# Layer-0 context LayerNorm statistics spread over several attention steps on the vector engine, with the context high-half cast moved to match

A Trainium2 kernel in raw Bass, reviewed for correctness before it was run.

## The reference

~~~python
import numpy as np
import jax
import jax.numpy as jnp
def _softmax(x, axis=-1):
    return jax.nn.softmax(x, axis=axis)
def _gelu(x):
    return jax.nn.gelu(x, approximate=True)
def _silu(x):
    return jax.nn.silu(x)
def _sigmoid(x):
    return jax.nn.sigmoid(x)
def _layernorm(x, axis=-1, eps=1e-05):
    m = jnp.mean(x, axis=axis, keepdims=True)
    v = jnp.var(x, axis=axis, keepdims=True)
    return (x - m) / jnp.sqrt(v + eps)
def _scatter_add(tgt, idx, src, axis=0):
    return tgt.at[idx].add(src)
def _segment_sum(src, seg, n):
    return jax.ops.segment_sum(src, seg, n)
kernel_name = 'mk_flamingo_gated_d2_seqx_r8_3b3645'
def setup_inputs(seed: int=0):
    np.random.seed(seed)
    _w = jnp.asarray
    def _rec_inputs():
        import jax
        import jax.numpy as jnp
        _rk = jax.random.key(seed)
        x = 0.0002279 + 0.9999 * jax.random.normal(jax.random.fold_in(_rk, 1), (16, 100, 128), jnp.float32)
        _lenS = 100 - jax.random.randint(jax.random.fold_in(_rk, 7), (16,), 0, max(1, 100 // 4) + 1, jnp.int32)
        _lenS2 = 1444 - jax.random.randint(jax.random.fold_in(_rk, 8), (16,), 0, max(1, 1444 // 4) + 1, jnp.int32)
        _ctx_1024P = jax.random.normal(jax.random.fold_in(_rk, 11), (16, 16, 128), jnp.float32)
        _ctx_1024c = jax.random.dirichlet(jax.random.fold_in(_rk, 511), 0.3 * jnp.ones((16,), jnp.float32), (16, 1444))
        _ctx_1024t = jnp.einsum('bsk,bkd->bsd', _ctx_1024c, _ctx_1024P)
        _ctx_1024t = _ctx_1024t * jax.lax.rsqrt(jnp.mean(jnp.square(_ctx_1024t)) + 1e-12) * 0.953939
        ctx_1024 = -0.000125008 + 0.999885 * (_ctx_1024t + 0.3 * jax.random.normal(jax.random.fold_in(_rk, 611), (16, 1444, 128), jnp.float32))
        _g = jax.random.normal(jax.random.fold_in(_rk, 9001), (2, 2), jnp.float32)
        _g = jnp.sign(_g) * jnp.maximum(jnp.abs(_g), 1.0) + (_g == 0) * 1.0
        g_xattn = _g[0]
        g_ffn = _g[1]
        return (x, ctx_1024, g_xattn, g_ffn)
    x, ctx_1024, g_xattn, g_ffn = _rec_inputs()
    def _L0_xattn_setup():
        import jax, jax.numpy as jnp
        import numpy as np
        DIM = 128
        HEADS = 8
        DIM_HEAD = 64
        INNER = HEADS * DIM_HEAD
        EPS = 1e-05
        def layernorm(x, w, b):
            mu = jnp.mean(x, axis=-1, keepdims=True)
            var = jnp.var(x, axis=-1, keepdims=True)
            return (x - mu) * jax.lax.rsqrt(var + EPS) * w + b
        key = jax.random.key(seed)
        ks = jax.random.split(key, 7)
        b, n_media, n_lat = (16, 256, 64)
        x = jax.random.normal(ks[0], (b, n_media, DIM), dtype=jnp.float32)
        latents = jax.random.normal(ks[1], (b, n_lat, DIM), dtype=jnp.float32)
        ln_m_w = jnp.ones((DIM,), jnp.float32)
        ln_m_b = jnp.zeros((DIM,), jnp.float32)
        ln_l_w = jnp.ones((DIM,), jnp.float32)
        ln_l_b = jnp.zeros((DIM,), jnp.float32)
        Wq = jax.random.normal(ks[2], (DIM, INNER), dtype=jnp.float32) * DIM ** (-0.5)
        Wkv = jax.random.normal(ks[3], (DIM, 2 * INNER), dtype=jnp.float32) * DIM ** (-0.5)
        Wout = jax.random.normal(ks[4], (INNER, DIM), dtype=jnp.float32) * INNER ** (-0.5)
        return {'x': x, 'latents': latents, 'ln_m_w': ln_m_w, 'ln_m_b': ln_m_b, 'ln_l_w': ln_l_w, 'ln_l_b': ln_l_b, 'Wq': Wq, 'Wkv': Wkv, 'Wout': Wout}
    _L0_xattn_all = _L0_xattn_setup()
    _L0_xattn_in = {k: v for k, v in _L0_xattn_all.items() if k in ('ln_m_w', 'ln_m_b', 'ln_l_w', 'ln_l_b', 'Wq', 'Wkv', 'Wout')}
    del _L0_xattn_all
    def _L0_ffn_setup():
        import jax, jax.numpy as jnp
        import numpy as np
        D_MODEL = 128
        key = jax.random.key(seed)
        k_x, k_w, k_a1, k_a2 = jax.random.split(key, 4)
        x = jax.random.normal(k_x, (4, 256, D_MODEL), dtype=jnp.float32)
        weight = jax.random.normal(k_w, (D_MODEL, D_MODEL), dtype=jnp.float32) * 0.02
        aux_weight1 = jax.random.normal(k_a1, (D_MODEL, D_MODEL), dtype=jnp.float32) * 0.02
        aux_weight2 = jax.random.normal(k_a2, (D_MODEL, D_MODEL), dtype=jnp.float32) * 0.02
        bias = jnp.zeros((D_MODEL,), dtype=jnp.float32)
        return {'x': x, 'weight': weight, 'aux_weight1': aux_weight1, 'aux_weight2': aux_weight2, 'bias': bias}
    _L0_ffn_all = _L0_ffn_setup()
    _L0_ffn_in = {k: v for k, v in _L0_ffn_all.items() if k in ('weight', 'aux_weight1', 'aux_weight2', 'bias')}
    del _L0_ffn_all
    def _L1_xattn_setup():
        import jax, jax.numpy as jnp
        import numpy as np
        B, NQ, NK = (4, 256, 256)
        QDIM = CDIM = 128
        H, DH = (16, 64)
        SCALE = DH ** (-0.5)
        WSTD = 0.02
        key = jax.random.key(seed)
        ks = jax.random.split(key, 6)
        inner = H * DH
        return {'x': jax.random.normal(ks[0], (B, NQ, QDIM), dtype=jnp.float32), 'context': jax.random.normal(ks[1], (B, NK, CDIM), dtype=jnp.float32), 'Wq': jax.random.normal(ks[2], (inner, QDIM), dtype=jnp.float32) * WSTD, 'Wk': jax.random.normal(ks[3], (inner, CDIM), dtype=jnp.float32) * WSTD, 'Wv': jax.random.normal(ks[4], (inner, CDIM), dtype=jnp.float32) * WSTD, 'Wo': jax.random.normal(ks[5], (QDIM, inner), dtype=jnp.float32) * WSTD, 'bo': jnp.zeros((QDIM,), dtype=jnp.float32)}
    _L1_xattn_all = _L1_xattn_setup()
    _L1_xattn_in = {k: v for k, v in _L1_xattn_all.items() if k in ('Wq', 'Wk', 'Wv', 'Wo', 'bo')}
    del _L1_xattn_all
    def _L1_ffn_setup():
        import jax, jax.numpy as jnp
        import numpy as np
        EPS = float(jnp.finfo(jnp.float32).eps)
        TOP_K = 2
        def rmsnorm(x, w):
            return x * jax.lax.rsqrt(jnp.mean(x * x, axis=-1, keepdims=True) + EPS) * w
        B, T, D_IN, D_MODEL, D_FF, D_OUT, E = (8, 128, 128, 128, 512, 128, 8)
        STD = 0.02
        key = jax.random.key(seed)
        ks = jax.random.split(key, 8)
        return {'s': jax.random.normal(ks[0], (B, T, D_IN), dtype=jnp.float32), 'W_in': STD * jax.random.normal(ks[1], (D_MODEL, D_IN), dtype=jnp.float32), 'in_norm_w': jnp.ones((D_MODEL,), dtype=jnp.float32), 'Wr': STD * jax.random.normal(ks[2], (E, D_MODEL), dtype=jnp.float32), 'expert_bias': jnp.zeros((E,), dtype=jnp.float32), 'Wg': STD * jax.random.normal(ks[3], (E, D_FF, D_MODEL), dtype=jnp.float32), 'Wu': STD * jax.random.normal(ks[4], (E, D_FF, D_MODEL), dtype=jnp.float32), 'Wd': STD * jax.random.normal(ks[5], (E, D_MODEL, D_FF), dtype=jnp.float32), 'enorm_w': jnp.ones((E, D_MODEL), dtype=jnp.float32), 'out_norm_w': jnp.ones((D_MODEL,), dtype=jnp.float32), 'W_out': STD * jax.random.normal(ks[6], (D_OUT, D_MODEL), dtype=jnp.float32)}
    _L1_ffn_all = _L1_ffn_setup()
    _L1_ffn_in = {k: v for k, v in _L1_ffn_all.items() if k in ('W_in', 'in_norm_w', 'Wr', 'expert_bias', 'Wg', 'Wu', 'Wd', 'enorm_w', 'out_norm_w', 'W_out')}
    del _L1_ffn_all
    return {'x': x, 'ctx_1024': ctx_1024, 'g_xattn': g_xattn, 'g_ffn': g_ffn, 'L0_xattn_ln_m_w': _L0_xattn_in['ln_m_w'], 'L0_xattn_ln_m_b': _L0_xattn_in['ln_m_b'], 'L0_xattn_ln_l_w': _L0_xattn_in['ln_l_w'], 'L0_xattn_ln_l_b': _L0_xattn_in['ln_l_b'], 'L0_xattn_Wq': _L0_xattn_in['Wq'], 'L0_xattn_Wkv': _L0_xattn_in['Wkv'], 'L0_xattn_Wout': _L0_xattn_in['Wout'], 'L0_ffn_weight': _L0_ffn_in['weight'], 'L0_ffn_aux_weight1': _L0_ffn_in['aux_weight1'], 'L0_ffn_aux_weight2': _L0_ffn_in['aux_weight2'], 'L0_ffn_bias': _L0_ffn_in['bias'], 'L1_xattn_Wq': _L1_xattn_in['Wq'], 'L1_xattn_Wk': _L1_xattn_in['Wk'], 'L1_xattn_Wv': _L1_xattn_in['Wv'], 'L1_xattn_Wo': _L1_xattn_in['Wo'], 'L1_xattn_bo': _L1_xattn_in['bo'], 'L1_ffn_W_in': _L1_ffn_in['W_in'], 'L1_ffn_in_norm_w': _L1_ffn_in['in_norm_w'], 'L1_ffn_Wr': _L1_ffn_in['Wr'], 'L1_ffn_expert_bias': _L1_ffn_in['expert_bias'], 'L1_ffn_Wg': _L1_ffn_in['Wg'], 'L1_ffn_Wu': _L1_ffn_in['Wu'], 'L1_ffn_Wd': _L1_ffn_in['Wd'], 'L1_ffn_enorm_w': _L1_ffn_in['enorm_w'], 'L1_ffn_out_norm_w': _L1_ffn_in['out_norm_w'], 'L1_ffn_W_out': _L1_ffn_in['W_out']}
def reference(x, ctx_1024, g_xattn, g_ffn, L0_xattn_ln_m_w, L0_xattn_ln_m_b, L0_xattn_ln_l_w, L0_xattn_ln_l_b, L0_xattn_Wq, L0_xattn_Wkv, L0_xattn_Wout, L0_ffn_weight, L0_ffn_aux_weight1, L0_ffn_aux_weight2, L0_ffn_bias, L1_xattn_Wq, L1_xattn_Wk, L1_xattn_Wv, L1_xattn_Wo, L1_xattn_bo, L1_ffn_W_in, L1_ffn_in_norm_w, L1_ffn_Wr, L1_ffn_expert_bias, L1_ffn_Wg, L1_ffn_Wu, L1_ffn_Wd, L1_ffn_enorm_w, L1_ffn_out_norm_w, L1_ffn_W_out):
    import jax
    import jax.numpy as jnp
    def _L0_xattn_ref(x, latents, ln_m_w, ln_m_b, ln_l_w, ln_l_b, Wq, Wkv, Wout):
        import jax, jax.numpy as jnp
        import numpy as np
        DIM = 128
        HEADS = 8
        DIM_HEAD = 64
        INNER = HEADS * DIM_HEAD
        EPS = 1e-05
        def layernorm(x, w, b):
            mu = jnp.mean(x, axis=-1, keepdims=True)
            var = jnp.var(x, axis=-1, keepdims=True)
            return (x - mu) * jax.lax.rsqrt(var + EPS) * w + b
        scale = DIM_HEAD ** (-0.5)
        xn = layernorm(x, ln_m_w, ln_m_b)
        ln = layernorm(latents, ln_l_w, ln_l_b)
        b = xn.shape[0]
        q = ln @ Wq
        kv_input = jnp.concatenate([xn, ln], axis=-2)
        kv = kv_input @ Wkv
        k, v = jnp.split(kv, 2, axis=-1)
        def to_heads(t):
            return t.reshape(b, t.shape[1], HEADS, DIM_HEAD).transpose(0, 2, 1, 3)
        q, k, v = (to_heads(q) * scale, to_heads(k), to_heads(v))
        sim = jnp.einsum('bhid,bhjd->bhij', q, k)
        attn = jax.nn.softmax(sim, axis=-1)
        out = jnp.einsum('bhij,bhjd->bhid', attn, v)
        out = out.transpose(0, 2, 1, 3).reshape(b, out.shape[2], INNER)
        return out @ Wout
    def _L0_ffn_ref(x, weight, aux_weight1, aux_weight2, bias):
        import jax, jax.numpy as jnp
        import numpy as np
        D_MODEL = 128
        h = jnp.einsum('btc,cd->btd', x, weight)
        h = jnp.einsum('btc,cd->btd', h, aux_weight1)
        h = jnp.einsum('btc,cd->btd', h, aux_weight2)
        return jnp.tanh(h + bias)
    def _L1_xattn_ref(x, context, Wq, Wk, Wv, Wo, bo):
        import jax, jax.numpy as jnp
        import numpy as np
        B, NQ, NK = (4, 256, 256)
        QDIM = CDIM = 128
        H, DH = (16, 64)
        SCALE = DH ** (-0.5)
        WSTD = 0.02
        b, nq, _ = x.shape
        nk = context.shape[1]
        q = (x @ Wq.T).reshape(b, nq, H, DH)
        k = (context @ Wk.T).reshape(b, nk, H, DH)
        v = (context @ Wv.T).reshape(b, nk, H, DH)
        sim = jnp.einsum('bihd,bjhd->bhij', q, k) * SCALE
        attn = jax.nn.softmax(sim, axis=-1)
        out = jnp.einsum('bhij,bjhd->bihd', attn, v).reshape(b, nq, H * DH)
        return out @ Wo.T + bo
    def _L1_ffn_ref(s, W_in, in_norm_w, Wr, expert_bias, Wg, Wu, Wd, enorm_w, out_norm_w, W_out):
        import jax, jax.numpy as jnp
        import numpy as np
        EPS = float(jnp.finfo(jnp.float32).eps)
        TOP_K = 2
        def rmsnorm(x, w):
            return x * jax.lax.rsqrt(jnp.mean(x * x, axis=-1, keepdims=True) + EPS) * w
        B, T, _ = s.shape
        x = s.reshape(B * T, -1)
        h = rmsnorm(x @ W_in.T, in_norm_w)
        logits = h @ Wr.T
        _, idx = jax.lax.top_k(logits + expert_bias, TOP_K)
        sel = jnp.take_along_axis(logits, idx, axis=-1)
        g_topk = jax.nn.softmax(sel, axis=-1)
        N = logits.shape[0]
        gates = jnp.zeros_like(logits).at[jnp.arange(N)[:, None], idx].set(g_topk)
        out = jnp.zeros_like(h)
        for e in range(Wg.shape[0]):
            gate = jax.nn.silu(h @ Wg[e].T)
            up = h @ Wu[e].T
            oe = rmsnorm(gate * up @ Wd[e].T, enorm_w[e])
            out = out + gates[:, e:e + 1] * oe
        s_hat = rmsnorm(out, out_norm_w) @ W_out.T
        return s_hat.reshape(B, T, -1)
    x = x + jnp.tanh(g_xattn[0]) * _L0_xattn_ref(ctx_1024, _layernorm(x, axis=-1), L0_xattn_ln_m_w, L0_xattn_ln_m_b, L0_xattn_ln_l_w, L0_xattn_ln_l_b, L0_xattn_Wq, L0_xattn_Wkv, L0_xattn_Wout)
    x = x + jnp.tanh(g_ffn[0]) * _L0_ffn_ref(_layernorm(x, axis=-1), L0_ffn_weight, L0_ffn_aux_weight1, L0_ffn_aux_weight2, L0_ffn_bias)
    x = x + jnp.tanh(g_xattn[1]) * _L1_xattn_ref(_layernorm(x, axis=-1), ctx_1024, L1_xattn_Wq, L1_xattn_Wk, L1_xattn_Wv, L1_xattn_Wo, L1_xattn_bo)
    x = x + jnp.tanh(g_ffn[1]) * _L1_ffn_ref(_layernorm(x, axis=-1), L1_ffn_W_in, L1_ffn_in_norm_w, L1_ffn_Wr, L1_ffn_expert_bias, L1_ffn_Wg, L1_ffn_Wu, L1_ffn_Wd, L1_ffn_enorm_w, L1_ffn_out_norm_w, L1_ffn_W_out)
    return x
_drawn_inputs = setup_inputs
def setup_inputs(seed=0):
    import zlib
    import numpy as np
    out = dict(_drawn_inputs(seed))
    spreads = {'g_ffn': (-1.0, 0.6),
     'L0_xattn_ln_m_w': (1.0, 0.2),
     'L0_xattn_ln_m_b': (0.0, 0.1),
     'L0_xattn_ln_l_w': (1.0, 0.2),
     'L0_xattn_ln_l_b': (0.0, 0.28),
     'L0_ffn_bias': (0.0, 0.1),
     'L1_xattn_bo': (0.0, 0.1),
     'L1_ffn_in_norm_w': (1.0, 0.2),
     'L1_ffn_expert_bias': (0.0, 0.1),
     'L1_ffn_enorm_w': (1.0, 0.2),
     'L1_ffn_out_norm_w': (1.0, 0.2)}
    factors = {'L0_ffn_weight': 3.673,
     'L0_ffn_aux_weight1': 3.247,
     'L0_ffn_aux_weight2': 3.595,
     'L1_xattn_Wq': 8.0,
     'L1_xattn_Wk': 7.9}
    for name, (base, spread) in spreads.items():
        noise = np.random.default_rng([zlib.crc32(name.encode()), seed]).standard_normal(out[name].shape)
        drawn = base * np.exp(spread * noise) if base else spread * noise
        out[name] = jnp.asarray(drawn.astype(out[name].dtype))
    for name, factor in factors.items():
        out[name] = (out[name] * factor).astype(out[name].dtype)
    return out
~~~

## The kernel before

This version passed the check below.

Parts that the change does not touch are left out, as marked.

~~~python
from contextlib import ExitStack
import concourse.bass as bass
from concourse import mybir
F32 = mybir.dt.float32
F16 = mybir.dt.float16
ALU = mybir.AluOpType
ACT = mybir.ActivationFunctionType
AX = mybir.AxisListType
P = 128
B, NQ, C = 16, 100, 128
NK = 1444
KT = (NK + P - 1) // P
KLAST = NK - (KT - 1) * P
CH = NK // 4
DH = 64
LN_EPS = 1e-5
RMS_EPS = 1.1920928955078125e-07
E, FF = 8, 512
FT = FF // P
WSCALE = 256.0
GROUP = 4
class Layer:
    def __init__(self, index, heads, with_latents):
        self.index = index
        self.heads = heads
        self.lat = with_latents
        self.T = (heads * NQ + P - 1) // P
        self.N = 2 * self.T
        self.KT = KT + (1 if with_latents else 0)
        self.groups = (self.KT + GROUP - 1) // GROUP
        self.qgroups = heads // GROUP
        self.early = 3
        self.maxes = 3 if with_latents else 2
        self.sums = 2 if with_latents else 1
        self.values_at = 3 if with_latents else 2
        first_q, first_x = (1, 4) if with_latents else (4, 8)
        self.sched = [[] for _ in range(self.N + 3)]
        for n in range(self.N + 3):
            self.sched[n].append(("Z", 0 if 3 <= n < self.T + 3 else 1, (n - 3) % self.T))
            if n % self.T == 3 and n < self.N:
                self.sched[n].append(("O", 1 - n // self.T, n // self.T))
            if n < self.N:
                t, into = n % self.T, 1 - n // self.T
                if first_q <= t < first_q + self.qgroups:
                    self.sched[n].append(("Q", into, t - first_q))
                if first_x <= t < first_x + 3:
                    self.sched[n].append(("X", into, t - first_x))
        self.sched[self.N + 2].append(("O", 1, 2))
        self.prologue = [("Q", 0, k) for k in range(self.qgroups)] + [("X", 0, k) for k in range(3)]
        self.flat = [s for step in self.sched[:self.N] for s in step]
        self.tail = [s for step in self.sched[self.N:] for s in step]
L0 = Layer(0, 8, True)
L1 = Layer(1, 16, False)
LOOPS = B // 2
class Count:
    def __init__(self, per0, per1, extra=0, credit=0):
        self.per = (per0, per1)
        self.base = (credit, credit + per0 * (LOOPS * L0.N + extra))
    def at(self, layer, i, n, k=0):
        per = self.per[layer.index]
        return i * (per * layer.N) + (self.base[layer.index] + per * n + k)
def flamingo_kernel(nc, a):
    ctx = ExitStack()
    with ctx:
        def sb(name, shape, dt=F32):
            return ctx.enter_context(nc.sbuf_tensor(name, shape, dt))
        def sem(name):
            return ctx.enter_context(nc.semaphore(name))
        x = sb("x", [P, B + 1, C])
        xq = sb("xq", [P, B + 1, C])
        xqT = sb("xqT", [P, (B + 1) * NQ])
        tmp = sb("tmp", [P, B, C])
        raw = sb("raw", [P, 2, KT, C])
        Xhi = sb("Xhi", [P, 2, KT + 1, C], F16)
        Xlo = sb("Xlo", [P, 2, KT + 1, C], F16)
        KW = (KT + 1) * P
        XThi = sb("XThi", [P, 2, KW], F16)
        XTlo = sb("XTlo", [P, 2, KW], F16)
        QW = L1.T * P
        QThi = sb("QThi", [P, 2, QW], F16)
        QTlo = sb("QTlo", [P, 2, QW], F16)
        prob = sb("prob", [P, 2, KW])
        PThi = sb("PThi", [P, 2, KW], F16)
        PTlo = sb("PTlo", [P, 2, KW], F16)
        Zs = sb("Zs", [P, 2, C])
        ZT = sb("ZT", [P, 2, QW])
        Amat = sb("Amat", [P, L0.heads + L1.heads, C])
        Mmat = sb("Mmat", [P, L0.heads + L1.heads, C])
        ident = sb("ident", [P, P])
        mx = sb("mx", [P, 2, 4])
        negm = sb("negm", [P, 2])
        lsum = sb("lsum", [P, 2, 4])
        lall = sb("lall", [P, 2])
        rinv = sb("rinv", [P, 2])
        stat6 = sb("stat6", [P, KT, 6])
        mv = sb("mv", [P, KT, 2])
        rstd_k = sb("rstd_k", [P, KT])
        nmean_k = sb("nmean_k", [P, KT])
        lnmw = sb("lnmw", [P, C])
        lnmb = sb("lnmb", [P, C])
# ... lines 101 to 125 left out
        LATC = slice(KT * P, KT * P + NQ)
        wraw = sb("wraw", [P, 48, C])
        wT = sb("wT", [P, 20, C])
        score = ctx.enter_context(nc.psum_tensor("score", [P, 4, 512], F32))
        turn = ctx.enter_context(nc.psum_tensor("turn", [P, 2, 512], F32))
        vbank = ctx.enter_context(nc.psum_tensor("vbank", [P, 512], F32))
        side = ctx.enter_context(nc.psum_tensor("side", [P, 512], F32))
        S = {n: sem(n) for n in """waited down_copied null_ready score_copied var_ready rstd_ready ms_ready coef_ready acc_ready act_ready ahi_ready alo_ready coef_step ctx_in0 ctx_in1 down_ready dve_chain
# ... lines 134 to 136 left out
            pt_hi pt_lo rinv_ready route_exp route_ready scaled score_ready sil_ready
            small_done small_ready sq_ready stat_step stats_ready sum_ready token_mm
            turned v_ready values_done values_hi w_hi w_lo w_turned weights_in x_final
            x_in xq_ready z_scaled zeros_ready""".split()}
# ... lines 141 to 150 left out
        class PieceCount:
# ... lines 152 to 160 left out
            def at(self, layer, i, m):
                done = sum(s[0] in self.kinds for s in (layer.flat + layer.tail)[:m])
                return i * self.loop[layer.index] + (self.start[layer.index] + self.pro[layer.index] + done)
        every = PieceCount("ZOQX")
        split = PieceCount("QX")
        def operands_complete(layer, par):
            last = [m for m, s in enumerate(layer.flat) if s[0] in "QX" and s[1] == par]
            return max(last) + 1
        PREPARED = B + 1
        def prepared(layer, i, ahead, per=1):
            return i * (2 * per) + (PREPARED * layer.index + ahead + 1) * per
        def loaded(layer, i, ahead):
            if ahead % 2:
                return i * 32 + (LOOPS * layer.index + 1) * 32
            return i * 32 + ((LOOPS + 1) * layer.index + ahead // 2 + 1) * 32
        GLUE = B // GROUP
        CHUNKS, UNITS = 8, 8 * FT
        PARAMS, WEIGHTS = 12, 13
# ... lines 179 to 194 left out
        FOLD = fold_groups()
        FOLDS = len(FOLD)
# ... lines 197 to 200 left out
        def _(sp):
# ... lines 202 to 225 left out
            def load(src, par):
                full = src[0:(KT - 1) * P, :].rearrange("(t p) c -> p t c", p=P)
                sp.dma_start(raw[:, par, 0:KT - 1, :], full).then_inc(S[f"ctx_in{par}"], 16)
                sp.dma_start(raw[:KLAST, par, KT - 1, :], src[(KT - 1) * P:NK, :]).then_inc(S[f"ctx_in{par}"], 16)
            c = a["ctx_1024"]
            sp.wait_ge(S["zeros_ready"], 1)
            for L in (L0, L1):
                if L is L1:
                    sp.wait_ge(S["values_done"], prepared(L0, LOOPS - 1, 2))
                    sp.wait_ge(S["piece_done"], every.at(L0, LOOPS - 1, len(L0.flat + L0.tail)))
                load(c[0], 0)
                load(c[1], 1)
                with sp.Fori(0, LOOPS - 1) as i:
                    for par in range(2):
                        sp.wait_ge(S["values_done"], prepared(L, i, par))
                        sp.sem_inc(S["waited"], 1)
                        m = operands_complete(L, 1) if par else 0
                        sp.wait_ge(S["piece_done"], every.at(L, i, m))
                        sp.sem_inc(S["waited"], 1)
                        load(c[bass.ds(2 * i + 2 + par, 1), :, :].rearrange("a k c -> (a k) c"), par)
                sp.wait_ge(S["values_done"], prepared(L, LOOPS - 1, 0))
                sp.wait_ge(S["piece_done"], every.at(L, LOOPS - 1, 0))
                load(c[0], 0)
# ... lines 249 to 269 left out
        def _(pool):
# ... lines 271 to 275 left out
            for par in range(2):
                nc.gpsimd.memset(raw[:, par, KT - 1, :], 0.0)
                nc.gpsimd.memset(Xhi[:, par, KT, :], 0.0)
                nc.gpsimd.memset(Xlo[:, par, KT, :], 0.0)
# ... lines 280 to 288 left out
            def prepare(L, i, ahead, bq):
                par = ahead % 2
                X = raw[:, par, :, :]
                done = prepared(L, i, ahead)
                if L.lat:
                    pool.wait_ge(S["stats_ready"], done)
                    nc.gpsimd.tensor_tensor(rstd_k[:, :], var_k[:, :], minus_half[:, 0:KT], ALU.pow).then_inc(S["scaled"], 1)
                    pool.wait_ge(S["scaled"], prepared(L, i, ahead, 3) - 2)
                    pool.sem_inc(S["waited"], 1)
                    for t in range(KT):
                        last = nc.gpsimd.tensor_scalar(raw[:, par, t, :], raw[:, par, t, :], nmean_k[:, t:t + 1],
                                                       rstd_k[:, t:t + 1], ALU.add, ALU.mult)
                    last.then_inc(S["scaled"], 1)
                    pool.wait_ge(S["scaled"], prepared(L, i, ahead, 3) - 1)
                    nc.gpsimd.tensor_tensor(X, X, lnmw[:, :].unsqueeze(1).to_broadcast([P, KT, C]),
                                            ALU.mult).then_inc(S["scaled"], 1)
                    pool.wait_ge(S["scaled"], prepared(L, i, ahead, 3))
                    nc.gpsimd.tensor_tensor(X, X, lnmb[:, :].unsqueeze(1).to_broadcast([P, KT, C]),
                                            ALU.add).then_inc(S["normed"], 1)
                    pool.wait_ge(S["normed"], done)
                pool.wait_ge(S["values_hi"], done)
                last = nc.gpsimd.tensor_tensor(Xlo[:, par, 0:KT, :], X, Xhi[:, par, 0:KT, :], ALU.subtract)
                if L.lat:
                    nc.gpsimd.tensor_tensor(Xlo[:NQ, par, KT, :],
                                            xq[:NQ, bass.ds(bq, 1), :].rearrange("p a c -> p (a c)"),
# ... lines 314 to 325 left out
            for L in (L0, L1):
                if L is L1:
                    power(3)
                    power(4)
                if L.lat:
                    pool.wait_ge(S["glue_T_done"], GLUE)
                prepare(L, 0, 0, 0)
# ... lines 333 to 337 left out
            with pool.Fori(0, E // 2) as i:
                for J in range(CHUNKS + 2):
                    for f in range(FT):
                        if J < CHUNKS:
                            u = J * FT + f
                            pool.wait_ge(S["ahi_ready"], i * UNITS + u + 1)
                            nc.gpsimd.tensor_tensor(alo[:, J % 2, f, :], actf[:, u % 2, :], ahi[:, J % 2, f, :],
                                                    ALU.subtract).then_inc(S["alo_ready"], 1)
                        if J >= 2 and f == 2:
                            d = J % 2
                            pool.wait_ge(S["ms_ready"], i * CHUNKS + J - 1)
# ... lines 349 to 352 left out
        def _(pe):
# ... lines 354 to 358 left out
            for n, group in enumerate(FOLD):
# ... lines 360 to 363 left out
                for s, (l, r) in enumerate(members):
                    o = score[:, n % 4, s * P:(s + 1) * P]
                    last = tr(o, l, ident[:, :]) if r is None else mm(o, l, r, start=True, stop=True)
                last.then_inc(S["fold_ready"], 1)
            for s, m in enumerate((0, 3, 4)):
# ... lines 369 to 386 left out
            def attention(L):
                A0 = 0 if L.lat else L0.heads
                def piece(i, idx, kind, par, k, bq):
                    pe.wait_ge(S["piece_done"], idx)
                    if kind == "Q":
                        for s in range(GROUP):
                            last = mm(side[:, s * NQ:(s + 1) * NQ], Amat[:, A0 + k * GROUP + s, :],
                                      xqT[:, bass.ds(bq * NQ, NQ)] if i is not None else xqT[:, 0:NQ],
                                      start=True, stop=True)
                    elif kind == "X":
                        for s in range(GROUP):
                            last = tr(side[:, s * P:(s + 1) * P], raw[:, par, k * GROUP + s, :], ident[:, :])
                    elif kind == "Z":
                        last = tr(side[:, 0:P], Zs[:, k, :], ident[:, :])
                    else:
                        for h in range(L.heads):
                            last = mm(side[:NQ, 0:C], ZT[:, par, h * NQ:(h + 1) * NQ], Mmat[:, A0 + h, :],
                                      start=(h == 0), stop=(h == L.heads - 1))
                    last.then_inc(S["piece_ready"], 1)
                for m, (kind, par, k) in enumerate(L.prologue):
                    if kind == "X":
                        if L.lat:
                            pe.wait_ge(S["normed"], prepared(L, 0, 0))
                        else:
                            pe.wait_ge(S["ctx_in0"], loaded(L, 0, 0))
                    piece(None, every.prologue(L, m), kind, par, k, 0)
                def scores(i, n, c):
                    bp, t = n // L.T, n % L.T
                    if t == 0 and c == 0:
                        m = operands_complete(L, 1) if bp else 0
                        pe.wait_ge(S["piece_done"], every.at(L, i, m))
                        pe.wait_ge(S["values_done"], prepared(L, i, bp))
                    if c % 2 == 0:
                        pe.wait_ge(S["score_copied"], copied_c.at(L, i, n - 1, c // 2 + 1))
                    qh, ql = (w[:, bp, t * P:(t + 1) * P] for w in (QThi, QTlo))
                    parts = [(slice(0, CH), slice(c * CH, (c + 1) * CH))]
                    if L.lat and c == 3:
                        parts.append((slice(CH, CH + NQ), LATC))
                    for o, s in parts:
# ... lines 426 to 451 left out
                def step(i, n, m):
                    cuts = [range(0, 4), range(4, 9), range(9, L.KT)]
                    early = L.early
                    for c in range(4):
                        if n < L.N:
                            scores(i, n, c)
                        if n <= L.N and c % 2:
                            turn_group(i, n, c // 2)
                        if c == 1:
# ... lines 461 to 467 left out
                    for kind, par, k in L.sched[n][1:]:
                        m += 1
                        if kind == "X":
                            if L.lat:
                                pe.wait_ge(S["normed"], prepared(L, i, 2 - par))
                            else:
                                pe.wait_ge(S[f"ctx_in{par}"], loaded(L, i, 2 - par))
                        piece(i, every.at(L, i, m), kind, par, k, 2 * i + (2 - par) if kind == "Q" else None)
                    if n <= L.N + 1:
                        values(i, n, cuts[1])
# ... lines 478 to 521 left out
            with pe.Fori(0, E // 2) as i:
                for J in range(CHUNKS + 1):
                    for f in range(FT):
# ... lines 525 to 537 left out
                        if J >= 1:
# ... lines 539 to 551 left out
                            if s == GROUP - 1:
                                last.then_inc(S["down_ready"], 1)
                    if J < CHUNKS and J % 4 < 3:
                        ep, k = J // 4, J % 4
                        turn_weights(1 - ep, k, i * 6 + 3 * (ep + 1) + k, (i + 1 + ep) * 48)
# ... lines 557 to 560 left out
        def _(act):
# ... lines 562 to 586 left out
            def attention(L):
                def split_hi(kind, par, k, value):
                    act.wait_ge(S["piece_ready"], value)
                    if kind == "Q":
                        fn(QThi[:, par, qcols(k)], side[:, 0:GROUP * NQ], ACT.Copy).then_inc(S["piece_hi"], 1)
                    else:
                        cols = slice(k * GROUP * P, (k + 1) * GROUP * P)
                        fn(XThi[:, par, cols], side[:, :], ACT.Copy).then_inc(S["piece_hi"], 1)
                def values_hi(i, ahead, bq):
                    par = ahead % 2
                    if L.lat:
                        act.wait_ge(S["normed"], prepared(L, i, ahead))
                        fn(Xhi[:NQ, par, KT, :], xq[:NQ, bass.ds(bq, 1), :].rearrange("p a c -> p (a c)"), ACT.Copy)
                        fn(XThi[:, par, LATC], xqT[:, bass.ds(bq * NQ, NQ)], ACT.Copy)
                    else:
                        act.wait_ge(S[f"ctx_in{par}"], loaded(L, i, ahead))
                    fn(Xhi[:, par, 0:KT, :], raw[:, par, :, :], ACT.Copy).then_inc(S["values_hi"], 1)
                act.wait_ge(S["zeros_ready"], 1)
                for m, (kind, par, k) in enumerate(L.prologue):
# ... lines 606 to 608 left out
                def step(i, n, m):
# ... lines 610 to 632 left out
                    if n <= L.N + 1:
                        act.wait_ge(S["v_ready"], v_c.at(L, i, n, 1))
                        act.wait_ge(S["rinv_ready"], rinv_c.at(L, i, n))
                        fn(Zs[:, n % 2, :], vbank[:, 0:C], ACT.Copy, scale=rinv[:, n % 2:n % 2 + 1]).then_inc(S["z_scaled"], 1)
                    if n < L.N and n % L.T == L.values_at:
                        ahead = n // L.T + 1
                        values_hi(i, ahead, 2 * i + ahead)
                    return m
                with act.Fori(0, LOOPS) as i:
# ... lines 642 to 665 left out
            with act.Fori(0, E // 2) as i:
                for J in range(CHUNKS + 2):
                    for f in range(FT):
# ... lines 669 to 673 left out
                        if J >= 2 and f < 2:
                            D = J - 2
                            if f == 0:
                                act.wait_ge(S["down_ready"], i * CHUNKS + D + 3)
                                act.wait_ge(S["acc_ready"], i * CHUNKS + D + 1)
                                fn(dsb[:NQ, D % 2, :, :], turn[:NQ, D % 2, :].rearrange("p (s c) -> p s c", c=C),
                                   ACT.Copy).then_inc(S["down_copied"], 1)
                                act.wait_ge(S["down_copied"], i * CHUNKS + D + 3)
                            for s in (2 * f, 2 * f + 1):
                                last = fn(sqs[:NQ, D % 2, s, :], dsb[:NQ, D % 2, s, :], ACT.Square,
                                          scale=1.0 / WSCALE ** 2, accum_out=ssq[:NQ, D % 2, s:s + 1])
                            if f == 1:
                                last.then_inc(S["sq_ready"], 1)
                    if J < CHUNKS and J % 4 < 3:
                        ep, k = J // 4, J % 4
                        weights_hi(1 - ep, k, i * 6 + 3 * (ep + 1) + k + 1)
            glue_copies(5)
        @block.vector
        def _(dve):
            v = nc.vector
            chain, norms = [0], [0]
            def link(ins):
                chain[0] += 1
                ins.then_inc(S["dve_chain"], 1)
                dve.wait_ge(S["dve_chain"], chain[0])
            dve.sem_inc(S["pt_lo"], 2)
            dve.sem_inc(S["score_copied"], 2)
            dve.sem_inc(S["rinv_ready"], 1)
            dve.sem_inc(S["act_ready"], 2)
            dve.sem_inc(S["acc_ready"], 2)
            def wide(stat):
                return stat.unsqueeze(2).to_broadcast([NQ, B, C])
            def over(vec):
                return vec.unsqueeze(1).to_broadcast([NQ, B, C])
            def norm(src, dst, eps, mean=True, ready=None):
                s0, s1, s2 = (small[:NQ, k, :] for k in range(3))
                if mean:
                    link(v.reduce_sum(s0, src, AX.X))
                    link(v.tensor_scalar(s1, s0, 1.0 / C, None, ALU.mult))
                    link(v.tensor_tensor(dst, src, wide(s1), ALU.subtract))
                    src = dst
                link(v.tensor_tensor(tmp[:NQ, :, :], src, src, ALU.mult))
                link(v.reduce_sum(s0, tmp[:NQ, :, :], AX.X))
                v.tensor_scalar(s1, s0, 1.0 / C, eps, ALU.mult, ALU.add).then_inc(S["var_ready"], 1)
                norms[0] += 1
                dve.wait_ge(S["rstd_ready"], norms[0])
                last = v.tensor_tensor(dst, src, wide(s2), ALU.mult)
                link(last) if ready is None else last.then_inc(ready, 1)
            v.memset(prob[:, 1, 0:NK], 0.0)
            v.memset(Xhi[:, 1, 0:KT, :], 0.0)
            v.memset(Xlo[:, 1, 0:KT, :], 0.0)
            v.memset(PThi[:, 0, :], 0.0)
            v.memset(PTlo[:, 0, :], 0.0)
            v.memset(ZT[:, 1, :], 0.0)
            v.memset(Zs[:, :, :], 0.0)
            v.memset(x[:, 0, :], 0.0)
            v.memset(rinv[:, :], 1.0)
            v.memset(lsum[:, :, :], 1.0).then_inc(S["null_ready"], 1)
            xv, xn = x[:NQ, 1:, :], xq[:NQ, 0:B, :]
            dve.wait_ge(S["zeros_ready"], 1)
            dve.wait_ge(S["x_in"], 16)
            norm(xv, xn, LN_EPS)
            norm(xn, xn, LN_EPS)
            dve.wait_ge(S["params_in"], 16 * PARAMS)
            link(v.tensor_tensor(xn, xn, over(lnlw[:NQ, :]), ALU.mult))
            v.tensor_tensor(xn, xn, over(lnlb[:NQ, :]), ALU.add).then_inc(S["xq_ready"], 1)
            dve.wait_ge(S["gates_tanh"], 1)
            link(v.tensor_scalar(obias[:, :], obias[:, :], gt[:, 1:2], None, ALU.mult))
            def attention(L):
                def stats(i, ahead):
                    par, done = ahead % 2, prepared(L, i, ahead)
                    dve.wait_ge(S[f"ctx_in{par}"], loaded(L, i, ahead))
                    for t in range(KT):
                        last = v.bn_stats(stat6[:, t, :], raw[:, par, t, :])
                    last.then_inc(S["stat_step"], 1)
                    dve.wait_ge(S["stat_step"], prepared(L, i, ahead, 2) - 1)
                    dve.sem_inc(S["waited"], 1)
                    for t in range(KT):
                        last = v.bn_aggr(mv[:, t, :], stat6[:, t, :])
                    last.then_inc(S["stat_step"], 1)
                    dve.wait_ge(S["stat_step"], prepared(L, i, ahead, 2))
                    dve.wait_ge(S["normed"], done - 1)
                    v.tensor_scalar(nmean_k[:, :], mv[:, :, 0], -1.0, None, ALU.mult)
                    v.tensor_scalar(var_k[:, :], mv[:, :, 1], LN_EPS, None, ALU.add).then_inc(S["stats_ready"], 1)
                def split_lo(kind, par, k, value):
                    dve.wait_ge(S["piece_hi"], value)
                    if kind == "Q":
                        v.tensor_tensor(QTlo[:, par, qcols(k)], side[:, 0:GROUP * NQ], QThi[:, par, qcols(k)],
                                        ALU.subtract).then_inc(S["piece_done"], 1)
                    else:
                        cols = slice(k * GROUP * P, (k + 1) * GROUP * P)
                        v.tensor_tensor(XTlo[:, par, cols], side[:, :], XThi[:, par, cols],
                                        ALU.subtract).then_inc(S["piece_done"], 1)
                if L.lat:
                    stats(0, 0)
                for m, (kind, par, k) in enumerate(L.prologue):
                    split_lo(kind, par, k, split.prologue(L, m) + 1)
                def copy_max(n, banks, cols, part):
                    out = prob[:, n % 2, cols]
                    if len(banks.shape) == 3:
                        out = out.rearrange("p (b c) -> p b c", b=2)
                    return v.tensor_scalar(out, banks, 1.0, None, ALU.mult, ALU.max, accum_out=mx[:, n % 2, part:part + 1])
                def pt_lo(i, n, k):
                    dve.wait_ge(S["pt_hi"], pthi_c.at(L, i, n, k + 1))
                    w = min(GROUP, L.KT - k * GROUP) * P
                    out = slice(k * GROUP * P, k * GROUP * P + w)
                    v.tensor_tensor(PTlo[:, (n - 1) % 2, out], turn[:, (n * L.groups + k) % 2, 0:w],
                                    PThi[:, (n - 1) % 2, out], ALU.subtract).then_inc(S["pt_lo"], 1)
                def step(i, n, m):
                    p, q = n % 2, (n - 1) % 2
                    if n < L.N:
                        dve.wait_ge(S["score_ready"], score_c.at(L, i, n, 1))
                        copy_max(n, score[:, 0:2, 0:CH], slice(0, 2 * CH), 0).then_inc(S["score_copied"], 1)
                    _, par, k = L.sched[n][0]
                    dve.wait_ge(S["piece_ready"], every.at(L, i, m) + 1)
                    v.tensor_copy(ZT[:, par, k * P:(k + 1) * P], side[:, 0:P]).then_inc(S["piece_done"], 1)
                    if n <= L.N:
                        pt_lo(i, n, 0)
                    if n < L.N:
                        dve.wait_ge(S["score_ready"], score_c.at(L, i, n, 2))
                        last = copy_max(n, score[:, 2:4, 0:CH], slice(2 * CH, NK), 1)
                        if L.lat:
                            last = copy_max(n, score[:, 3, CH:CH + NQ], LATC, 2)
                        last.then_inc(S["score_copied"], 1)
                        dve.wait_ge(S["score_copied"], copied_c.at(L, i, n, 2))
                        v.reduce_max(negm[:, p:p + 1], mx[:, p, 0:L.maxes], AX.X, negate=True).then_inc(S["negm_ready"], 1)
                    if n <= L.N:
                        for k in range(1, L.early):
                            pt_lo(i, n, k)
                    for kind, par, k in L.sched[n][1:]:
                        m += 1
                        if kind in "QX":
                            split_lo(kind, par, k, split.at(L, i, m) + 1)
                        else:
                            dve.wait_ge(S["piece_ready"], every.at(L, i, m) + 1)
                            xb = x[:NQ, bass.ds(2 * i + k, 1), :].rearrange("p a c -> p (a c)")
                            v.tensor_tensor(xb, side[:NQ, 0:C], xb, ALU.add).then_inc(S["piece_done"], 1)
                    if n <= L.N:
                        dve.wait_ge(S["z_scaled"], z_c.at(L, i, n))
                        dve.wait_ge(S["exp_done"], exp_c.at(L, i, n))
                        src = lsum[:, q, 0:1]
                        if L.sums > 1:
                            v.tensor_tensor(lall[:, q:q + 1], lsum[:, q, 0:1], lsum[:, q, 1:2], ALU.add).then_inc(S["sum_ready"], 1)
                            dve.wait_ge(S["sum_ready"], i * L.N + (n + 1))
                            src = lall[:, q:q + 1]
                        v.reciprocal(rinv[:, q:q + 1], src).then_inc(S["rinv_ready"], 1)
                        for k in range(L.early, L.groups):
                            pt_lo(i, n, k)
                    if L.lat and n < L.N and n % L.T == 0:
                        stats(i, n // L.T + 1)
                    return m + 1
                with dve.Fori(0, LOOPS) as i:
                    m = 0
                    for n in range(L.N):
                        m = step(i, n, m)
                for n in range(L.N, L.N + 3):
                    m = step(LOOPS - 1, n, m)
            attention(L0)
            dve.wait_ge(S["piece_done"], every.at(L0, LOOPS - 1, len(L0.flat + L0.tail)))
            dve.wait_ge(S["values_done"], prepared(L0, LOOPS - 1, 2))
            norm(xv, xn, LN_EPS, ready=S["xq_ready"])
            for k in range(GLUE):
                part = tmp[:NQ, k * GROUP:(k + 1) * GROUP, :]
                dve.wait_ge(S["token_mm"], k + 1)
                ps = score[:NQ, k, :].rearrange("p (s c) -> p s c", c=C)
                v.tensor_tensor(part, ps, fbias[:NQ, :].unsqueeze(1).to_broadcast([NQ, GROUP, C]),
                                ALU.add).then_inc(S["ffn_biased"], 1)
            for k in range(GLUE):
                part = tmp[:NQ, k * GROUP:(k + 1) * GROUP, :]
                xk = xv[:, k * GROUP:(k + 1) * GROUP, :]
                dve.wait_ge(S["ffn_tanh"], k + 1)
                link(v.scalar_tensor_tensor(out=xk, in0=part, scalar=gt[:NQ, 2:3], in1=xk, op0=ALU.mult, op1=ALU.add))
            norm(xv, xn, LN_EPS, ready=S["xq_ready"])
            link(v.tensor_tensor(xv, xv, over(obias[:NQ, :]), ALU.add))
            attention(L1)
            dve.wait_ge(S["piece_done"], every.at(L1, LOOPS - 1, len(L1.flat + L1.tail)))
            norm(xv, xn, LN_EPS, ready=S["xq_ready"])
            for k in range(GLUE):
                dve.wait_ge(S["token_mm"], GLUE + k + 1)
                link(v.tensor_copy(xq[:NQ, k * GROUP:(k + 1) * GROUP, :],
                                   score[:NQ, k, :].rearrange("p (s c) -> p s c", c=C)))
            norm(xn, xn, RMS_EPS, mean=False)
            v.tensor_tensor(xn, xn, over(innw[:NQ, :]), ALU.mult).then_inc(S["xq_ready"], 1)
            dve.wait_ge(S["h_hi"], 1)
            v.tensor_tensor(hTlo[:, 0:B * NQ], xqT[:, 0:B * NQ], hThi[:, 0:B * NQ], ALU.subtract).then_inc(S["h_split"], 1)
            R = [route[:NQ, k, :].rearrange("p (b e) -> p b e", e=E) for k in range(8)]
            st = [small[:NQ, k, :] for k in range(8)]
            def each(s):
                return s.unsqueeze(2).to_broadcast([NQ, B, E])
            io = iota8[:NQ, :].unsqueeze(1).to_broadcast([NQ, B, E])
            dve.wait_ge(S["logits_ready"], 1)
            link(v.tensor_copy(R[0], vbank[:NQ, 0:B * E].rearrange("p (b e) -> p b e", e=E)))
            link(v.tensor_tensor(R[1], R[0], ebias[:NQ, :].unsqueeze(1).to_broadcast([NQ, B, E]), ALU.add))
            for pick in (2, 3):
                link(v.reduce_max(st[0], R[1], AX.X))
                link(v.tensor_tensor(R[6], R[1], each(st[0]), ALU.is_equal))
                link(v.tensor_tensor(R[7], R[6], io, ALU.mult))
                link(v.tensor_reduce(st[1], R[7], AX.X, ALU.min))
                link(v.tensor_tensor(R[pick], io, each(st[1]), ALU.is_equal))
                link(v.scalar_tensor_tensor(out=R[1], in0=R[pick], scalar=-3.0e38, in1=R[1], op0=ALU.mult, op1=ALU.add))
            link(v.tensor_tensor(R[2], R[2], R[3], ALU.add))
            link(v.tensor_scalar(R[3], R[2], -1.0, 3.0e38, ALU.add, ALU.mult))
            link(v.tensor_tensor(R[3], R[3], R[0], ALU.add))
            link(v.reduce_max(st[0], R[3], AX.X))
            link(v.tensor_tensor(R[6], R[0], each(st[0]), ALU.subtract))
            link(v.tensor_tensor(R[6], R[6], R[2], ALU.mult))
            v.tensor_copy(R[4], R[6]).then_inc(S["route_ready"], 1)
            dve.wait_ge(S["route_exp"], 1)
            link(v.tensor_tensor(R[5], R[5], R[2], ALU.mult))
            link(v.reduce_sum(st[0], R[5], AX.X))
            link(v.reciprocal(st[1], st[0]))
            link(v.tensor_tensor(R[0], R[5], each(st[1]), ALU.mult))
            link(v.memset(tmp[:NQ, :, :], 0.0))
            def weights_lo(ep, k, value):
                dve.wait_ge(S["w_hi"], value)
# ... lines 889 to 892 left out
            with dve.Fori(0, E // 2) as i:
                for J in range(CHUNKS + 3):
                    for f in range(FT):
# ... lines 896 to 905 left out
                        if J >= 3:
# ... lines 907 to 920 left out
                            if f == 3:
                                last.then_inc(S["coef_step"], 1)
                                dve.wait_ge(S["coef_step"], base + 2)
                                v.tensor_tensor(tmp[:NQ, j * 4:(j + 1) * 4, :], tmp[:NQ, j * 4:(j + 1) * 4, :],
                                                term[:NQ, d, :, :], ALU.add).then_inc(S["acc_ready"], 1)
                        if 2 <= J < CHUNKS + 2 and f == 1:
                            dve.wait_ge(S["sq_ready"], i * CHUNKS + J - 1)
                            v.tensor_scalar(coef[:NQ, J % 2, 0, :], ssq[:NQ, J % 2, :], 1.0 / C, RMS_EPS, ALU.mult,
                                            ALU.add).then_inc(S["ms_ready"], 1)
                    if J < CHUNKS and J % 4 < 3:
                        ep, k = J // 4, J % 4
                        weights_lo(1 - ep, k, i * 6 + 3 * (ep + 1) + k + 1)
# ... lines 933 to 942 left out
_INS = ['x', 'ctx_1024', 'g_xattn', 'g_ffn', 'L0_xattn_ln_m_w', 'L0_xattn_ln_m_b', 'L0_xattn_ln_l_w',
# ... lines 944 to 947 left out
_OUTS = [((B, NQ, C), 'float32')]
def kernel(**inputs):
# ... lines 950 to 955 left out
    for name in _INS:
        a = _np.ascontiguousarray(inputs[name])
        arrays[f"in_{name}_dram"] = a
        args[name] = nc.dram_tensor(f"in_{name}_dram", a.shape, _mybir.dt.from_np(a.dtype), kind="ExternalInput").ap()
    for i, (shape, dtype) in enumerate(_OUTS):
        dt = _mybir.dt.from_np(_np.dtype(dtype))
        args["out"] = nc.dram_tensor(f"out_{i}_dram", shape, dt, kind="ExternalOutput").ap()
# ... lines 963 to 966 left out
~~~

## The change

In layer 0 the vector engine used to compute all twelve `bn_stats` and the aggregation of the next context in one burst at the end of steps 0 and 7. The change cuts the `bn_stats` into four quarters of three tiles. They are issued at the start and end of the first two steps of each batch, and the aggregation runs at the start of the third step. `values_at` moves from 3 to 4, so the scalar engine asks for the normalised context one step later and does not stall while GpSimd finishes. The aim is to keep long statistics bursts out of the path that evacuates scores and transposes.

~~~diff
--- before.py
+++ after.py
@@ -31,9 +31,9 @@
         self.qgroups = heads // GROUP
         self.early = 3
         self.maxes = 3 if with_latents else 2
         self.sums = 2 if with_latents else 1
-        self.values_at = 3 if with_latents else 2
+        self.values_at = 4 if with_latents else 2
         first_q, first_x = (1, 4) if with_latents else (4, 8)
         self.sched = [[] for _ in range(self.N + 3)]
         for n in range(self.N + 3):
             self.sched[n].append(("Z", 0 if 3 <= n < self.T + 3 else 1, (n - 3) % self.T))
@@ -739,14 +739,18 @@
             v.tensor_tensor(xn, xn, over(lnlb[:NQ, :]), ALU.add).then_inc(S["xq_ready"], 1)
             dve.wait_ge(S["gates_tanh"], 1)
             link(v.tensor_scalar(obias[:, :], obias[:, :], gt[:, 1:2], None, ALU.mult))
             def attention(L):
+                def row_stats(i, ahead, quarter):
+                    par, each = ahead % 2, KT // 4
+                    if quarter == 0:
+                        dve.wait_ge(S[f"ctx_in{par}"], loaded(L, i, ahead))
+                    for t in range(quarter * each, (quarter + 1) * each):
+                        last = v.bn_stats(stat6[:, t, :], raw[:, par, t, :])
+                    if quarter == 3:
+                        last.then_inc(S["stat_step"], 1)
                 def stats(i, ahead):
-                    par, done = ahead % 2, prepared(L, i, ahead)
-                    dve.wait_ge(S[f"ctx_in{par}"], loaded(L, i, ahead))
-                    for t in range(KT):
-                        last = v.bn_stats(stat6[:, t, :], raw[:, par, t, :])
-                    last.then_inc(S["stat_step"], 1)
+                    done = prepared(L, i, ahead)
                     dve.wait_ge(S["stat_step"], prepared(L, i, ahead, 2) - 1)
                     dve.sem_inc(S["waited"], 1)
                     for t in range(KT):
                         last = v.bn_aggr(mv[:, t, :], stat6[:, t, :])
@@ -764,8 +768,10 @@
                         cols = slice(k * GROUP * P, (k + 1) * GROUP * P)
                         v.tensor_tensor(XTlo[:, par, cols], side[:, :], XThi[:, par, cols],
                                         ALU.subtract).then_inc(S["piece_done"], 1)
                 if L.lat:
+                    for quarter in range(4):
+                        row_stats(0, 0, quarter)
                     stats(0, 0)
                 for m, (kind, par, k) in enumerate(L.prologue):
                     split_lo(kind, par, k, split.prologue(L, m) + 1)
                 def copy_max(n, banks, cols, part):
@@ -780,8 +786,12 @@
                     v.tensor_tensor(PTlo[:, (n - 1) % 2, out], turn[:, (n * L.groups + k) % 2, 0:w],
                                     PThi[:, (n - 1) % 2, out], ALU.subtract).then_inc(S["pt_lo"], 1)
                 def step(i, n, m):
                     p, q = n % 2, (n - 1) % 2
+                    if L.lat and n < L.N and n % L.T < 2:
+                        row_stats(i, n // L.T + 1, 2 * (n % L.T))
+                    if L.lat and n < L.N and n % L.T == 2:
+                        stats(i, n // L.T + 1)
                     if n < L.N:
                         dve.wait_ge(S["score_ready"], score_c.at(L, i, n, 1))
                         copy_max(n, score[:, 0:2, 0:CH], slice(0, 2 * CH), 0).then_inc(S["score_copied"], 1)
                     _, par, k = L.sched[n][0]
@@ -818,10 +828,10 @@
                             src = lall[:, q:q + 1]
                         v.reciprocal(rinv[:, q:q + 1], src).then_inc(S["rinv_ready"], 1)
                         for k in range(L.early, L.groups):
                             pt_lo(i, n, k)
-                    if L.lat and n < L.N and n % L.T == 0:
-                        stats(i, n // L.T + 1)
+                    if L.lat and n < L.N and n % L.T < 2:
+                        row_stats(i, n // L.T + 1, 2 * (n % L.T) + 1)
                     return m + 1
                 with dve.Fori(0, LOOPS) as i:
                     m = 0
                     for n in range(L.N):
~~~

## The check

The check is the build for the chip, then a run in the instruction-level simulator with its race detector on. The run must end, and the outputs must be finite and agree with the reference within bounds. The ways it can end:

A. it passes
B. a data race: two accesses to the same memory (SBUF, PSUM or DRAM) that nothing orders, a PSUM bank conflict among them
C. a semaphore race: a wait that different increments can meet, or an increment or clear that is not ordered with a wait and can change what the wait sees
D. deadlock or hang: instructions wait on each other for ever, whether the build finds the cycle, the simulator stops, or the run times out
E. NaN or inf turns up in an output or on the way
F. wrong values: finite, but they differ from the reference by more than the check allows
G. a read of memory that was never written or still holds another tile's data, or an access out of bounds
H. the build refuses the kernel: no space, an operand or instruction that the hardware rules do not allow, or a check of the builder such as low-precision accumulation
I. the chip stops the program with an error

## The review, before the run

**Coverage.** `KT` is 12, so `each = KT // 4` is 3 and quarters 0 to 3 cover tiles 0 to 11 exactly. L0 has `T` = 7 and `N` = 14. Quarters 0 and 1 fall at the start and end of steps 0 and 7, and quarters 2 and 3 at steps 1 and 8. `stats` runs at the start of steps 2 and 9. Every new call tests `n < L.N`, so the three tail steps add nothing. The prologue runs all four quarters before `stats(0, 0)`. `stats` no longer uses `par`, so dropping it is harmless.

**`stat_step`.** The prologue leaves 2. For trip i, quarter 3 of ahead 1 brings it to 4i+3, and `prepared(L, i, 1, 2) - 1` is 4i+3. The last `bn_aggr` brings 4i+4, which is the next wait. Ahead 2 uses 4i+5 and 4i+6. All increments and waits are on the vector engine in order. Only the last `bn_stats` increments; as before, it stands for the earlier ones through in-order completion, now with other instructions between.

**`stat6`, `mv` (single buffers).** New `bn_stats` writes follow the previous `stats`, which waited for its `bn_aggr`. The next `bn_aggr` write to `mv` follows a wait on a `bn_stats` issued after the old `mv` reads. Safe.

**`nmean_k`, `var_k`.** `dve.wait_ge(S["normed"], done - 1)` still precedes the overwrite, so GpSimd has finished with the old values.

**`raw`.** Only quarter 0 waits on `ctx_in`; the other quarters follow it on the same engine. GpSimd normalises in place after `stats_ready`, which comes after all four quarters. The next load waits on `values_done`, which follows `stats_ready`, and on `piece_done`. The padding rows of the last tile, which the DMA does not rewrite, are ordered by `normed` and again through `ctx_in`.

**Deadlock from the earlier `ctx_in` wait (least trusted place).**
- Start of step 0, trip i, needs `ctx_in1` ≥ 32(i+1). That load needs `values_done` for ahead 1 of trip i-1 and pieces through `operands_complete(L, 1)`, whose last X piece is in step 6 of that trip. The vector engine has passed it.
- Start of step 7 needs `ctx_in0` ≥ 32(i+2). That load needs `prepared(L, i, 0)` and `every.at(L, i, 0)`, both from before trip i.
- At i = 7 this is 288, or nine loads: one initial, seven in the loop and the dummy `load(c[0], 0)`. `ctx_in1` needs 256, which is eight loads.

**Deadlock from later statistics.** TensorE's X pieces start at step 4 and wait on `normed`. That follows `stats`, placed at the start of vector step 2 before its score wait. ScalarE's `values_hi` is at the end of step 4, after the visible `Zs` work, and GpSimd reaches `normed` before it waits on `values_hi`. TensorE asks for `values_done` only at step 7, so there is no cycle. For ahead 2 the places are 9, 11 and 14, the last being step 0 of the next trip. The drain into the glue waits for the final `values_done`, produced by step 11.

**`Xhi`, `XThi` reuse at step 4.** Values lag scores by two steps, so parity 1 of the last trip is read through step 1, and ScalarE has waited on `v_ready` for that step. Parity 0 is read through step 8 and rewritten at step 11. The latent columns of `XThi` are disjoint from the X pieces' columns 0 to 1535, and scores of that parity are finished. Later is safer here than the old step 3.

**PSUM and numerics.** The moved instructions touch SBUF only, so the PSUM page's bank × quadrant collision rule gains no new case. The arithmetic on the same data is unchanged. L1 skips all of it because of `L.lat`, and its `values_at` is still 2.

**Remaining doubt.** The hidden body of ScalarE's step, or some transitive ordering once provided by statistics at the end of step 0. Steps without statistics already run without that ordering.

Chances: A 91%, B 3%, C 2%, D 2%, E 0.5%, F 0.5%, G 0.5%, H 0.4%, I 0.1%.
Forecast: A

## The result

The version passed the check.

## Which parts matter

Each of these was run through the same check:

- the change without its part at lines 35 to 35 (from `self.values_at = 3 if with_latents else 2`) of the kernel before: passed the check
- the change without its part at lines 768 to 768 (from `stats(0, 0)`) of the kernel before: deadlocked ("DeadlockException: Deadlock detected! / simulate(): machine quiescent with 29 timeline(s) still parked — deadlock: /   core 0 I-288: parked on SemWait { wait: SyncWait { sync_type: semaphore, id: 152, ant_name: Some("stats_ready"), wait_mode: sem_ge_imm, wait_value: Some(1), wait_reg: None }, receive_overhead_ns: 35 }")

## Why

**The statistics count closes in every trip.** `stats` waits for `stat_step` at `prepared(L, i, ahead, 2) - 1`. Only the last `bn_stats` of quarter 3 and the last `bn_aggr` increment that semaphore. For the prologue the two wait values are 1 and 2. For ahead 1 of trip i they are 4i+3 and 4i+4, and for ahead 2 they are 4i+5 and 4i+6. In code order the vector engine issues quarters 0 and 1 in step 0 and quarters 2 and 3 in step 1, then calls `stats` at the start of step 2. Steps 7, 8 and 9 repeat this for ahead 2. Every producer therefore precedes its waiter in the one vector stream.

**The run with a part left out shows what a missing producer does.** Without the prologue's `row_stats(0, 0, quarter)` loop, `stats(0, 0)` still waits for `stat_step` to reach 1. The only increments left, in `stats` after that wait and in the loop's `row_stats`, come later on the same engine. The vector engine therefore stops before it reaches `then_inc(S["stats_ready"], 1)`. The tool reported an instruction parked on `stats_ready` with wait value 1. That matches `pool.wait_ge(S["stats_ready"], done)` in GpSimd's `prepare(L, 0, 0, 0)`, the only waiter on that semaphore in the printed lines. The report does not print the vector engine's own wait; this link is read from the code.

**The earlier context wait is still satisfiable.** Quarter 0 now waits on `ctx_in` at the start of steps 0 and 7. Ahead 1 needs 32(i+1) on `ctx_in1`. From the second trip on, that load waits for `values_done` of ahead 1 of the previous trip, which TensorE already awaited at step 7 there, and for pieces through the last parity-1 `X`, in step 6 of the previous trip, which the vector engine has already passed. Ahead 2 needs 32(i+2) on `ctx_in0`, whose load waits only for work before trip i. In the last trip this is 288, nine loads, and the ninth is the extra `load(c[0], 0)` after the loop.

**The later statistics still come early enough.** TensorE's `X` pieces start at steps 4 and 11 and wait on `normed`. GpSimd gives `normed` after `stats_ready`, and the vector engine gives that at the start of steps 2 and 9. Had `stats` been placed after step 4's `split_lo`, the engine would wait there for `piece_hi`, which needs the `X` transpose, which needs `normed`, which needs that later `stats`. That would be a cycle (not run).

**Buffer reuse is ordered as before.** `stat6` and `mv` have a single slot each, but the next `bn_stats` follows the wait for the previous `bn_aggr`, and the next `bn_aggr` follows a wait for a `bn_stats` issued after the old reads of `mv`. `nmean_k` and `var_k` are overwritten only after `dve.wait_ge(S["normed"], done - 1)`. GpSimd's in-place writes to `raw` follow `stats_ready`, hence all four quarters. Dropping quarter 1 or 2 from the loop would leave three tiles of stale statistics without stalling anything; dropping quarter 0 would also drop the `ctx_in` wait (neither was run).

**Moving `values_at` is not needed to pass the check.** The version with 3 kept also passed. At either step the last reads of the old `Xhi` parity are behind a `v_ready` wait, and `stats` at step 2 precedes both.

**Not settled.** The quarter placement inside `step` was not run with parts left out. No timing is shown, so whether the spreading helps is open.

## On a chip

The pass says nothing about speed on a chip: the SBUF page of the Trainium skill says that a VectorE instruction with two SBUF inputs and a GpSimd instruction that reads SBUF can block each other, and the change moves GpSimd's normalisation next to different vector work. That affects time, not the ordering argued above. No chip run is shown.

## The review in hindsight

The forecast was right. The deciding steps were the `stat_step` count, with real values for the prologue and both parities, and the walk through the earlier `ctx_in` waits down to the ninth load at 288. The review also placed `stats` at steps 2 and 9 ahead of the `X` pieces at 4 and 11, which rules out the likeliest cycle.

Its line "The prologue leaves 2" rests on the four added quarter calls, and the run without them deadlocked as that count predicts. It did not single them out as the lines on which start-up depends.

One statement goes too far: "Later is safer here than the old step 3." By the review's own account, the last old reads of that parity are covered by the `v_ready` wait for step 1, so step 3 was already ordered. The run that kept 3 passed.

## What to carry to other kernels

When one routine is split into a producing part and a waiting part on the same in-order engine, check every call site, the prologue included, for a producer earlier in that engine's stream than the waiter. Here the run with the prologue calls left out parked, and the wait in the tool's message was on a semaphore further down the chain, so trace from the reported wait back to whoever should have raised it. Leaving one part of a change out also shows which edits the check does not need in order to pass: the moved cast step was one.
